# Second pass: reciprocal degrees from scaled identity blocks, first-chunk sums in another PSUM bank, and the hand-over from pass one reordered

A Trainium2 kernel in raw Bass, reviewed for correctness before it was run.

## The reference

~~~python
import numpy as np
import jax
import jax.numpy as jnp
def _softmax(x, axis=-1):
    return jax.nn.softmax(x, axis=axis)
def _gelu(x):
    return jax.nn.gelu(x, approximate=True)
def _silu(x):
    return jax.nn.silu(x)
def _sigmoid(x):
    return jax.nn.sigmoid(x)
def _layernorm(x, axis=-1, eps=1e-05):
    m = jnp.mean(x, axis=axis, keepdims=True)
    v = jnp.var(x, axis=axis, keepdims=True)
    return (x - m) / jnp.sqrt(v + eps)
def _scatter_add(tgt, idx, src, axis=0):
    return tgt.at[idx].add(src)
def _segment_sum(src, seg, n):
    return jax.ops.segment_sum(src, seg, n)
kernel_name = 'mk_gnn_resnorm_d2_gnn_r32_424d79'
def setup_inputs(seed: int=0):
    np.random.seed(seed)
    _w = jnp.asarray
    def _rec_inputs():
        import jax
        import jax.numpy as jnp
        _gk = jax.random.key(seed)
        x = -0.000202 + 1 * jax.random.normal(jax.random.fold_in(_gk, 1), (3125, 128), jnp.float32)
        src = jax.random.randint(jax.random.fold_in(_gk, 2), (100000,), 0, 3125, jnp.int32)
        dst = jnp.minimum((3125 * jax.random.uniform(jax.random.fold_in(_gk, 3), (100000,)) ** 2.0).astype(jnp.int32), 99999)
        _o = jnp.argsort(dst, stable=True)
        src = src[_o]
        dst = dst[_o]
        edge_type_9 = jax.random.randint(jax.random.fold_in(_gk, 13), (100000,), 0, 9, jnp.int32)
        return (x, src, dst, edge_type_9)
    x, src, dst, edge_type_9 = _rec_inputs()
    def _L0_gnn_setup():
        import jax, jax.numpy as jnp
        import numpy as np
        NUM_EDGE_TYPES = 8
        HIDDEN = 128
        N_NODES = 50000
        N_EDGES = 18750
        def _gru_cell(x, h, W_ih, W_hh, b_ih, b_hh):
            H = h.shape[-1]
            gi = x @ W_ih.T + b_ih
            gh = h @ W_hh.T + b_hh
            i_r, i_z, i_n = (gi[:, :H], gi[:, H:2 * H], gi[:, 2 * H:])
            h_r, h_z, h_n = (gh[:, :H], gh[:, H:2 * H], gh[:, 2 * H:])
            r = jax.nn.sigmoid(i_r + h_r)
            z = jax.nn.sigmoid(i_z + h_z)
            n = jnp.tanh(i_n + r * h_n)
            return (1.0 - z) * n + z * h
        key = jax.random.key(seed)
        ks = jax.random.split(key, 10)
        H = HIDDEN
        h = jax.random.normal(ks[0], (N_NODES, H), dtype=jnp.float32)
        edge_index = jax.random.randint(ks[1], (2, N_EDGES), 0, N_NODES, dtype=jnp.int32)
        edge_type = jax.random.randint(ks[2], (N_EDGES,), 0, NUM_EDGE_TYPES + 1, dtype=jnp.int32)
        s = 1.0 / np.sqrt(H)
        W_msg = jax.random.uniform(ks[3], (H, H), jnp.float32, -s, s)
        b_msg = jax.random.uniform(ks[4], (H,), jnp.float32, -s, s)
        edge_embed = jax.random.normal(ks[5], (NUM_EDGE_TYPES + 1, H), dtype=jnp.float32)
        W_ih = jax.random.uniform(ks[6], (3 * H, H), jnp.float32, -s, s)
        W_hh = jax.random.uniform(ks[7], (3 * H, H), jnp.float32, -s, s)
        b_ih = jax.random.uniform(ks[8], (3 * H,), jnp.float32, -s, s)
        b_hh = jax.random.uniform(ks[9], (3 * H,), jnp.float32, -s, s)
        return {'h': h, 'edge_index': edge_index, 'edge_type': edge_type, 'num_nodes': N_NODES, 'W_msg': W_msg, 'b_msg': b_msg, 'edge_embed': edge_embed, 'W_ih': W_ih, 'W_hh': W_hh, 'b_ih': b_ih, 'b_hh': b_hh}
    _L0_gnn_all = _L0_gnn_setup()
    _L0_gnn_in = {k: v for k, v in _L0_gnn_all.items() if k in ('W_msg', 'b_msg', 'edge_embed', 'W_ih', 'W_hh', 'b_ih', 'b_hh')}
    del _L0_gnn_all
    def _L1_gnn_setup():
        import jax, jax.numpy as jnp
        import numpy as np
        N_NODES = 10000
        N_EDGES = 20000
        IN, HID, OUT = (128, 256, 128)
        def _mean_agg(h, src, dst, n_nodes):
            summed = jax.ops.segment_sum(h[src], dst, num_segments=n_nodes)
            deg = jax.ops.segment_sum(jnp.ones_like(dst, dtype=h.dtype), dst, num_segments=n_nodes)
            return summed / jnp.maximum(deg, 1.0)[:, None]
        def _sage_layer(h, src, dst, w_self, w_neigh, b):
            neigh = _mean_agg(h, src, dst, h.shape[0])
            return h @ w_self + neigh @ w_neigh + b
        key = jax.random.key(seed)
        ks = jax.random.split(key, 8)
        scale_in = 1.0 / np.sqrt(IN)
        scale_hid = 1.0 / np.sqrt(HID)
        return {'x': jax.random.normal(ks[0], (N_NODES, IN), dtype=jnp.float32), 'w_self1': jax.random.normal(ks[1], (IN, HID), dtype=jnp.float32) * scale_in, 'w_neigh1': jax.random.normal(ks[2], (IN, HID), dtype=jnp.float32) * scale_in, 'b1': jnp.zeros((HID,), dtype=jnp.float32), 'w_self2': jax.random.normal(ks[3], (HID, OUT), dtype=jnp.float32) * scale_hid, 'w_neigh2': jax.random.normal(ks[4], (HID, OUT), dtype=jnp.float32) * scale_hid, 'b2': jnp.zeros((OUT,), dtype=jnp.float32), 'src': jax.random.randint(ks[5], (N_EDGES,), 0, N_NODES, dtype=jnp.int64 if jax.config.jax_enable_x64 else jnp.int32), 'dst': jax.random.randint(ks[6], (N_EDGES,), 0, N_NODES, dtype=jnp.int64 if jax.config.jax_enable_x64 else jnp.int32)}
    _L1_gnn_all = _L1_gnn_setup()
    _L1_gnn_in = {k: v for k, v in _L1_gnn_all.items() if k in ('w_self1', 'w_neigh1', 'b1', 'w_self2', 'w_neigh2', 'b2')}
    del _L1_gnn_all
    return {'x': x, 'src': src, 'dst': dst, 'edge_type_9': edge_type_9, 'L0_gnn_W_msg': _L0_gnn_in['W_msg'], 'L0_gnn_b_msg': _L0_gnn_in['b_msg'], 'L0_gnn_edge_embed': _L0_gnn_in['edge_embed'], 'L0_gnn_W_ih': _L0_gnn_in['W_ih'], 'L0_gnn_W_hh': _L0_gnn_in['W_hh'], 'L0_gnn_b_ih': _L0_gnn_in['b_ih'], 'L0_gnn_b_hh': _L0_gnn_in['b_hh'], 'L1_gnn_w_self1': _L1_gnn_in['w_self1'], 'L1_gnn_w_neigh1': _L1_gnn_in['w_neigh1'], 'L1_gnn_b1': _L1_gnn_in['b1'], 'L1_gnn_w_self2': _L1_gnn_in['w_self2'], 'L1_gnn_w_neigh2': _L1_gnn_in['w_neigh2'], 'L1_gnn_b2': _L1_gnn_in['b2']}
def reference(x, src, dst, edge_type_9, L0_gnn_W_msg, L0_gnn_b_msg, L0_gnn_edge_embed, L0_gnn_W_ih, L0_gnn_W_hh, L0_gnn_b_ih, L0_gnn_b_hh, L1_gnn_w_self1, L1_gnn_w_neigh1, L1_gnn_b1, L1_gnn_w_self2, L1_gnn_w_neigh2, L1_gnn_b2):
    import jax
    import jax.numpy as jnp
    def _L0_gnn_ref(h, edge_index, edge_type, num_nodes, W_msg, b_msg, edge_embed, W_ih, W_hh, b_ih, b_hh):
        import jax, jax.numpy as jnp
        import numpy as np
        NUM_EDGE_TYPES = 8
        HIDDEN = 128
        N_NODES = 50000
        N_EDGES = 18750
        def _gru_cell(x, h, W_ih, W_hh, b_ih, b_hh):
            H = h.shape[-1]
            gi = x @ W_ih.T + b_ih
            gh = h @ W_hh.T + b_hh
            i_r, i_z, i_n = (gi[:, :H], gi[:, H:2 * H], gi[:, 2 * H:])
            h_r, h_z, h_n = (gh[:, :H], gh[:, H:2 * H], gh[:, 2 * H:])
            r = jax.nn.sigmoid(i_r + h_r)
            z = jax.nn.sigmoid(i_z + h_z)
            n = jnp.tanh(i_n + r * h_n)
            return (1.0 - z) * n + z * h
        src = edge_index[0]
        dst = edge_index[1]
        src_h = h[src] @ W_msg.T + b_msg
        emb = edge_embed[jnp.clip(edge_type, 0, NUM_EDGE_TYPES)]
        msg = src_h + emb
        messages = jax.ops.segment_sum(msg, dst, num_segments=num_nodes)
        h_new = _gru_cell(messages, h[:num_nodes], W_ih, W_hh, b_ih, b_hh)
        result = jnp.zeros_like(h).at[:num_nodes].set(h_new)
        return result
    def _L1_gnn_ref(x, w_self1, w_neigh1, b1, w_self2, w_neigh2, b2, src, dst):
        import jax, jax.numpy as jnp
        import numpy as np
        N_NODES = 10000
        N_EDGES = 20000
        IN, HID, OUT = (128, 256, 128)
        def _mean_agg(h, src, dst, n_nodes):
            summed = jax.ops.segment_sum(h[src], dst, num_segments=n_nodes)
            deg = jax.ops.segment_sum(jnp.ones_like(dst, dtype=h.dtype), dst, num_segments=n_nodes)
            return summed / jnp.maximum(deg, 1.0)[:, None]
        def _sage_layer(h, src, dst, w_self, w_neigh, b):
            neigh = _mean_agg(h, src, dst, h.shape[0])
            return h @ w_self + neigh @ w_neigh + b
        h = _sage_layer(x, src, dst, w_self1, w_neigh1, b1)
        h = jax.nn.relu(h)
        h = _sage_layer(h, src, dst, w_self2, w_neigh2, b2)
        return h
    edge_index = jnp.stack([src, dst])
    x = _layernorm(x + _L0_gnn_ref(x, edge_index, edge_type_9, 3125, L0_gnn_W_msg, L0_gnn_b_msg, L0_gnn_edge_embed, L0_gnn_W_ih, L0_gnn_W_hh, L0_gnn_b_ih, L0_gnn_b_hh), axis=-1)
    x = _layernorm(x + _L1_gnn_ref(x, L1_gnn_w_self1, L1_gnn_w_neigh1, L1_gnn_b1, L1_gnn_w_self2, L1_gnn_w_neigh2, L1_gnn_b2, src, dst), axis=-1)
    return x
_drawn_inputs = setup_inputs
def setup_inputs(seed=0):
    import zlib
    import numpy as np
    out = dict(_drawn_inputs(seed))
    spreads = {'L1_gnn_b1': (0.0, 0.1), 'L1_gnn_b2': (0.0, 0.1)}
    factors = {'L0_gnn_b_ih': 7.566, 'L0_gnn_b_hh': 8.0}
    for name, (base, spread) in spreads.items():
        noise = np.random.default_rng([zlib.crc32(name.encode()), seed]).standard_normal(out[name].shape)
        drawn = base * np.exp(spread * noise) if base else spread * noise
        out[name] = jnp.asarray(drawn.astype(out[name].dtype))
    for name, factor in factors.items():
        out[name] = (out[name] * factor).astype(out[name].dtype)
    return out
~~~

## The kernel before

This version passed the check below.

Parts that the change does not touch are left out, as marked.

~~~python
import concourse.bass as bass
from concourse import mybir
from contextlib import ExitStack
N, E, F, H2, NTYPE = 3125, 100000, 128, 256, 9
P = 128
TILES = -(-N // P)
LAST = N - (TILES - 1) * P
LASTW = 64
DW = (TILES - 1) * P + LASTW
CHUNKS = -(-E // P)
FULL = E // P
TAIL = E - FULL * P
U = 6
V = U // 2
SHARES = ((0, 1), (2, 3), (4,))
LEAST = len(SHARES)
LAG = 3
DIVIDE = -(-(1 << 16) // U)
assert all(n * DIVIDE >> 16 == n // U for n in range(CHUNKS + U)) and (CHUNKS + U) * DIVIDE < 1 << 24
CP = CHUNKS + LEAST * U
DIGITS, GROUPS = 5, 5
SPAN = GROUPS * P
PAD_DST = 4000
CENTER = N // 2
NC = TILES // 4
PARTS = 3
CUTS = {"early": (0, 9, 18, TILES), "p1": (0, 5, 10, TILES), "p2": (0, 9, 18, TILES)}
SCRATCH = 2048
def graph_kernel(nc, x, xT, dst_c, dst_t, src_c, src_t, typ_c, typ_t, wmsgT, bmsg, embed, wihT, whhT,
# ... lines 30 to 32 left out
    ALU, ACT, AX = mybir.AluOpType, mybir.ActivationFunctionType, mybir.AxisListType
    SIZE = {fp32: 4, i32: 4, u32: 4, bf16: 2, fp16: 2}
# ... lines 35 to 54 left out
    AT = place([AT_at], "AT", [P, TILES, DW], bf16)
# ... lines 56 to 59 left out
    D = place(r, "D", [P, U, P], bf16)
# ... lines 61 to 79 left out
    S = place(r, "S", [P, U, SPAN], bf16)
# ... lines 81 to 85 left out
    T = place(r, "T", [P, CP, NTYPE], bf16)
# ... lines 87 to 141 left out
    with ctx:
        PS = ctx.enter_context(nc.psum_tensor("PS", [P, 8, 512], fp32))
        sems = {}
        def sem(name):
            if name not in sems:
                sems[name] = ctx.enter_context(nc.semaphore(name))
# ... lines 148 to 170 left out
        def general_rows(dve, v, general):
            def call(n):
                with dve.If(general):
                    if n == 0:
                        dve.wait_ge(sem("g_edges_in"), 96)
                        v.tensor_copy(g_dst[:, :], g_dst_i[:, :])
                        v.tensor_scalar(g_typ[:, :], g_typ_i[:, :], 0.0, float(NTYPE - 1), ALU.max, ALU.min).then_inc(sem("g_start"), 1)
                    else:
                        dve.wait_ge(sem("g_copied"), n)
                        v.memset(flag[:, 2:3], 0.0).then_inc(sem("g_start"), 1)
                    dve.wait_ge(sem("g_start"), n + 1)
                    with dve.Fori(0, CHUNKS) as c:
                        dve.wait_ge(sem("g_used"), c + n * CHUNKS)
                        v.tensor_scalar(g_onehot[:, :], g_iota[:, :], g_dst[:, ds(c, 1)], None, ALU.is_equal).then_inc(sem("g_onehot_set"), 1)
                        if n == 0:
                            v.tensor_scalar(g_rows[:, 0:NTYPE], g_iota[:, 0:NTYPE], g_typ[:, ds(c, 1)], None, ALU.is_equal).then_inc(sem("g_types_set"), 1)
                        else:
                            v.tensor_copy(g_idx[:, :], g_src[:, ds(c, 1)]).then_inc(sem("g_idx_set"), 1)
                with dve.Else():
                    dve.nop()
# ... lines 191 to 196 left out
        def _(sp):
# ... lines 198 to 218 left out
            with sp.Else():
                sp.nop()
            def pass1(q, w, cols, rows):
                if not isinstance(q, int) or q > 0:
                    sp.wait_ge(sem("p1_y"), q)
                sp.dma_start(slot[2][:, 0:cols], xT[:, ds(q * 512, cols)]).then_inc(sem("p1_xT_in"), 16)
                sp.wait_ge(sem("p1_x1"), q + 1)
                if rows == P:
                    sp.dma_start(x1_dram[ds(q * 512, 512), :].rearrange("(t p) f -> p t f", p=P),
                                 slot[5][:, :].rearrange("p (t f) -> p t f", f=F)).then_inc(sem("p1_x1_out"), 16)
                else:
                    sp.dma_start(x1_dram[ds(q * 512, LASTW), :], slot[5][0:LASTW, 0:F]).then_inc(sem("p1_x1_out"), 16)
            sp.wait_ge(sem("x_split"), NC + 1)
            with sp.Fori(0, NC) as q:
# ... lines 233 to 285 left out
        def _(pool):
# ... lines 287 to 297 left out
            g.memset(before[:, :], 1.0)
            g.memset(ident[:, :], 0.0).then_inc(sem("filled"), 1)
            pool.wait_ge(sem("filled"), 1)
            g.affine_select(out=before[:, :], in_=before[:, :], compare_op=ALU.is_gt, fill=0.0,
# ... lines 302 to 305 left out
            with pool.Fori(0, TILES) as t:
                lo = first_of_tile(pool, t)
                nb, st = batches_of_tile(pool, t)
                with pool.Fori(0, nb) as i:
                    c0 = first_chunk(lo, i)
                    k = st + i
                    for h in range(2):
                        half = slice(h * V, h * V + V)
                        pool.wait_ge(sem("dist_set"), k * 2 + (h + 1))
                        g.tensor_tensor(diff[:, half, :], iota_h[:, 0:P].unsqueeze(1).to_broadcast([P, V, P]),
                                        dst_f[:, ds(c0 + h * V, V)].unsqueeze(2).to_broadcast([P, V, P]), ALU.subtract).then_inc(sem("diff_set"), 1)
            pool.wait_ge(sem("tiles_summed"), TILES)
            g.memset(xp[:, TILES - 1, :, :], 0.0).then_inc(sem("xp_zeroed"), 1)
            pool.wait_ge(sem("digits_stored"), (TILES + 1) * DIGITS)
            g.memset(x1p[:, TILES - 1, :, :], 0.0).then_inc(sem("x1p_zeroed"), 1)
            general = is_general_after_flag(pool)
            with pool.If(general):
# ... lines 323 to 367 left out
        def _(dve):
# ... lines 369 to 424 left out
            def source_batch(c0, k):
                for u in range(U):
# ... lines 427 to 429 left out
                    v.tensor_scalar(S[:, u, :], iota_h[:, :], src_col[:, ds(c0 + u, 1)], src_w[:, ds(c0 + u, 1)],
                                    ALU.is_equal, ALU.mult).then_inc(sem("S_set"), 1)
            def source_rows(t, between):
                lo = first_of_tile(dve, t)
# ... lines 434 to 446 left out
            def x_rest(c):
                dve.wait_ge(sem("x_hi"), c + 1)
                rows, k = (P, 4) if c < NC else (LAST, 1)
                staged = xstage[0:rows, 4 * c:4 * c + k, :]
                v.tensor_tensor(staged, staged, xp[0:rows, 4 * c:4 * c + k, 0, :], ALU.subtract).then_inc(sem("x_rest"), 1)
            x_rest(0)
            for c in range(NC + 1):
                rows, k = (P, 4) if c < NC else (LAST, 1)
                if c < NC:
                    x_rest(c + 1)
                else:
                    dve.wait_ge(sem("xp_zeroed"), 1)
                rest = xstage[0:rows, 4 * c:4 * c + k, :]
                mid, low = (xp[0:rows, 4 * c:4 * c + k, n, :] for n in (1, 2))
                dve.wait_ge(sem("x_rest"), c + 1)
                v.tensor_copy(mid, rest).then_inc(sem("x_mid"), 1)
# ... lines 463 to 467 left out
            v.tensor_reduce(verdict[:, :], count[:, :, :], AX.XY, ALU.add).then_inc(sem("verdict_set"), 1)
            dve.wait_ge(sem("verdict_sum"), 1)
            then(v.tensor_scalar(flag[:, 0:1], PS[0:1, 7, 0:1], float(E), None, ALU.not_equal))
            v.tensor_copy(flag_i[:, 0:1], flag[:, 0:1]).then_inc(sem("flag_set"), 1)
            general = is_general_after_flag(dve)
            calls = general_rows(dve, v, general)
            calls(0)
            calls(1)
            dve.wait_ge(sem("types_ready"), 1)
            then(v.tensor_reduce(ideg[:, :], Cn[:, 0:TILES, :], AX.X, ALU.add))
            then(v.tensor_scalar(ideg[:, :], ideg[:, :], 1.0, None, ALU.max))
            then(v.reciprocal(ideg[:, :], ideg[:, :]))
            def pass1(q, w, last):
                rows, k = (LASTW, 1) if last else (P, 4)
                sT, mT, x_, rr, zz, tt, nn = (slot[n][:, 0:w] for n in range(7))
                dve.wait_ge(sem("p1_m_sum"), q + 1)
                v.tensor_copy(mT, PS[:, 3, 0:w]).then_inc(sem("p1_m"), 1)
                dve.wait_ge(sem("p1_gates"), q + 1)
                dve.wait_ge(sem("p1_r"), q + 1)
                dve.wait_ge(sem("p1_x1_out"), 16 * q)
                dve.wait_ge(sem("p1_low"), q)
                v.scalar_tensor_tensor(out=tt, in0=PS[:, 7, 0:w], scalar=gate_b[:, 5:6], in1=rr, op0=ALU.add, op1=ALU.mult).then_inc(sem("p1_t"), 1)
                dve.wait_ge(sem("p1_t"), 2 * q + 1)
                v.tensor_tensor(tt, tt, PS[:, 6, 0:w], ALU.add).then_inc(sem("p1_t"), 1)
                dve.wait_ge(sem("p1_n"), q + 1)
                v.tensor_tensor(rr, x_, nn, ALU.subtract).then_inc(sem("p1_e"), 1)
                v.tensor_tensor(tt, x_, nn, ALU.add).then_inc(sem("p1_e"), 1)
                dve.wait_ge(sem("p1_e"), 3 * q + 1)
                v.tensor_tensor(zz, zz, rr, ALU.mult).then_inc(sem("p1_e"), 1)
                dve.wait_ge(sem("p1_e"), 3 * q + 3)
                v.tensor_tensor(zz, zz, tt, ALU.add).then_inc(sem("p1_y"), 1)
                dve.wait_ge(sem("p1_yT"), q + 1)
                norm("p1", q, rows, k, lambda n: PS[0:rows, 3, n * F:(n + 1) * F], slot[5], "p1_x1")
            def norm(name, q, rows, k, row_of, to, done, par=None):
                for n in range(k):
                    ins = v.bn_stats(stats[0:rows, n, :], row_of(n))
# ... lines 504 to 508 left out
                    ins = v.bn_aggr(meanvar[0:rows, n, :], stats[0:rows, n, :])
                ins.then_inc(sem(f"{name}_norm"), 1)
                dve.wait_ge(sem(f"{name}_sd"), q + 1)
                v.reciprocal(rstd[0:rows, 0:k], sd[0:rows, 0:k]).then_inc(sem(f"{name}_norm"), 1)
                dve.wait_ge(sem(f"{name}_norm"), 3 * q + 3)
                for n in range(k):
                    ins = v.tensor_scalar(to[0:rows, n * F:(n + 1) * F], row_of(n), meanvar[0:rows, n, 0:1],
                                          rstd[0:rows, n:n + 1], ALU.subtract, ALU.mult)
                ins.then_inc(sem(done), 1)
            with dve.Fori(0, NC) as q:
                pass1(q, 512, False)
            pass1(NC, LASTW, True)
            dve.wait_ge(sem("p1_x1"), NC + 1)
            dve.wait_ge(sem("p1_hi"), NC + 1)
            dve.wait_ge(sem("p1_low"), NC + 1)
            dve.wait_ge(sem("p1_yT"), NC + 1)
            v.memset(stats[:, 0, 0:1], 0.0).then_inc(sem("p1_done"), 1)
            calls(2)
            def mean_neighbours(q, w):
                nT, dg = slot[0][:, 0:w], slot[7][:, 0:w]
                dve.wait_ge(sem("p2_deg_sum"), q + 1)
                v.tensor_scalar(dg, PS[:, 5, 0:w], 1.0, None, ALU.max).then_inc(sem("p2_deg"), 1)
                dve.wait_ge(sem("p2_deg"), 2 * q + 1)
                v.reciprocal(dg, dg).then_inc(sem("p2_deg"), 1)
                dve.wait_ge(sem("p2_deg"), 2 * q + 2)
                dve.wait_ge(sem("p2_agg"), q + 1)
                dve.wait_ge(sem("p2_low"), q)
                v.tensor_tensor(nT, PS[:, 0, 0:w], dg, ALU.mult).then_inc(sem("p2_n"), 1)
            def residual(q, last):
                rows, k = (LASTW, 1) if last else (P, 4)
                dve.wait_ge(sem("p2_y_sum"), q + 1)
                dve.wait_ge(sem("p2_res_out"), 16 * q)
                v.tensor_tensor(slot[5][0:rows, 0:k * F].rearrange("p (t f) -> p t f", f=F),
                                PS[0:rows, 4, 0:k * F].rearrange("p (t f) -> p t f", f=F),
                                b2_b[0:rows, :].unsqueeze(1).to_broadcast([rows, k, F]), ALU.add).then_inc(sem("p2_res"), 1)
            mean_neighbours(0, 512)
            with dve.Fori(1, NC) as q:
                residual(q - 1, False)
                mean_neighbours(q, 512)
            residual(NC - 1, False)
            mean_neighbours(NC, LASTW)
            residual(NC, True)
            dve.wait_ge(sem("p2_low"), NC + 1)
            dve.wait_ge(sem("p2_res"), NC + 1)
            dve.wait_ge(sem("p2_y_out"), 16 * (NC + 1))
            dve.wait_ge(sem("p2_res_out"), 16 * (NC + 1))
            v.memset(stats[:, 0, 0:1], 0.0).then_inc(sem("p2_done"), 1)
            calls(3)
            def pass3(q, par, last):
                rows, k = (LAST, 1) if last else (P, 4)
                total = slot[4 + par][0:rows, 0:k * F]
                dve.wait_ge(sem("p3_agg"), q + 1)
                dve.wait_ge(sem("p3_out"), q)
                v.tensor_reduce(total.rearrange("p (t f) -> p t f", f=F),
                                PS[0:rows, 4 * par:4 * par + k, 0:PARTS * F].rearrange("p t (s f) -> p t f s", s=PARTS),
                                AX.X, ALU.add).then_inc(sem("p3_sum"), 1)
                dve.wait_ge(sem("p3_sum"), 3 * q + 1)
                dve.wait_ge(sem(f"p3_in{par}"), (q - par) * 16 + 32)
                for n in range(k):
                    cols = slice(n * F, (n + 1) * F)
                    ins = v.scalar_tensor_tensor(out=total[:, cols], in0=total[:, cols], scalar=ideg[0:rows, ds(4 * q + n, 1)],
                                                 in1=slot[par][0:rows, cols], op0=ALU.mult, op1=ALU.add)
                ins.then_inc(sem("p3_sum"), 1)
                dve.wait_ge(sem("p3_sum"), 3 * q + 2)
# ... lines 573 to 582 left out
        def _(pe):
# ... lines 584 to 592 left out
            def count_tile(t, par):
# ... lines 594 to 598 left out
                with pe.Fori(0, nb) as i:
                    k = st + i
                    for u in range(U):
# ... lines 602 to 607 left out
                        mm(PS[:, 2 * par + 1, 0:P], rows, S[:, u, 512:SPAN], start=False, stop=False)
                        mm(PS[:, 2 * par + 1, P:P + NTYPE], rows, T_now[:, u, :], start=False, stop=False).then_inc(sem("items_done"), 1)
                mm(PS[:, 2 * par, :], zero[:, :], zeros, start=False, stop=True)
                mm(PS[:, 2 * par + 1, 0:P + NTYPE], zero[:, :], zeros_b, start=False, stop=True).then_inc(sem("tiles_summed"), 1)
            def turn_tile(t):
                pe.wait_ge(sem("packed_out"), t + 1)
# ... lines 614 to 638 left out
            pe.wait_ge(sem("verdict_set"), 1)
            mm(PS[0:1, 7, 0:1], ones[:, 0:1], verdict[:, :], start=True, stop=True).then_inc(sem("verdict_sum"), 1)
            early_share(2).then_inc(sem("early_sums"), 1)
            general = is_general_after_flag(pe)
            def general_sum(n, width):
                with pe.If(general):
                    per = 4 * F // width * width if n else 512
                    banks = 1 if n == 0 else 7
                    pe.wait_ge(sem("g_start"), n + 1)
                    for b in range(banks):
                        mm(PS[:, b, :], zero[:, :], zeros, start=True, stop=False)
                    with pe.Fori(0, CHUNKS) as c:
                        pe.wait_ge(sem("g_onehot_set"), c + n * CHUNKS + 1)
                        if n == 0:
                            pe.wait_ge(sem("g_types_set"), c + 1)
                        else:
                            pe.wait_ge(sem("g_rows_in"), (c + (n - 1) * CHUNKS) * 16 + 16)
                        for t in range(TILES):
                            where = PS[:, 0, t * NTYPE:(t + 1) * NTYPE] if n == 0 else PS[:, t // 4, (t % 4) * F:(t % 4 + 1) * F]
                            ins = mm(where, g_onehot[:, t * P:(t + 1) * P], g_rows[:, 0:width], start=False, stop=False)
                        ins.then_inc(sem("g_used"), 1)
                    for b in range(banks):
                        ins = mm(PS[:, b, :], zero[:, :], zeros, start=False, stop=True)
                    ins.then_inc(sem("g_summed"), 1)
                    pe.wait_ge(sem("g_copied"), n + 1)
                with pe.Else():
                    pe.nop()
            general_sum(0, NTYPE)
            general_sum(1, F)
            def agg_staged(name, q, w):
                pe.wait_ge(sem(f"{name}_sum_staged"), q + 1)
                for n in range(-(-w // P)):
                    rows = min(P, w - n * P)
                    ins = nc.tensor.transpose(PS[:, 0, n * P:n * P + rows], g_stage[0:rows, n, :], ident[0:rows, 0:rows])
                ins.then_inc(sem(f"{name}_agg"), 1)
            def agg_share(name, parts, q, w, share):
                with pe.If(general):
                    if share == 2:
                        agg_staged(name, q, w)
                    else:
                        pe.nop()
                with pe.Else():
                    for j in range(CUTS[name][share], CUTS[name][share + 1]):
                        for s in range(PARTS):
                            ins = mm(PS[:, 0, 0:w], parts[:, j, s, :], AT[:, j, ds(q * 512, w)],
                                     start=(j == 0 and s == 0), stop=(j == TILES - 1 and s == PARTS - 1))
                    if share == 2:
                        ins.then_inc(sem(f"{name}_agg"), 1)
                pe.nop()
            def turn_types(name, q, w):
                pe.wait_ge(sem(f"{name}_types_staged"), q + 1)
                for n in range(-(-w // P)):
                    rows = min(P, w - n * P)
                    ins = nc.tensor.transpose(PS[0:NTYPE, 2, n * P:n * P + rows], c_stage[0:rows, n, :], ident[0:rows, 0:rows])
                ins.then_inc(sem(f"{name}_typeT"), 1)
            def messages(q, w):
                pe.wait_ge(sem("p1_s"), q + 1)
                pe.wait_ge(sem("p1_c"), q + 1)
                pe.wait_ge(sem("p1_x1"), q)
                mm(PS[:, 3, 0:w], wmsg_s[:, :], slot[0][:, 0:w], start=True, stop=False)
                mm(PS[:, 3, 0:w], emb_b[:, :], slot[7][0:NTYPE, 0:w], start=False, stop=True).then_inc(sem("p1_m_sum"), 1)
            def gates(q, w):
                pe.wait_ge(sem("p1_m"), q + 1)
                pe.wait_ge(sem("p1_xT_in"), 16 * (q + 1))
                m, x_ = slot[1][:, 0:w], slot[2][:, 0:w]
                for g in range(2):
                    mm(PS[:, 4 + g, 0:w], wih_s[:, g, :], m, start=True, stop=False)
                    mm(PS[:, 4 + g, 0:w], whh_s[:, g, :], x_, start=False, stop=True).then_inc(sem("p1_gate"), 1)
                mm(PS[:, 7, 0:w], whh_s[:, 2, :], x_, start=True, stop=True)
                mm(PS[:, 6, 0:w], wih_s[:, 2, :], m, start=True, stop=True).then_inc(sem("p1_gates"), 1)
            def rows_back(q, w):
                pe.wait_ge(sem("p1_y"), q + 1)
                for n in range(-(-w // P)):
                    rows = min(P, w - n * P)
                    ins = nc.tensor.transpose(PS[0:rows, 3, n * P:(n + 1) * P], slot[4][:, n * P:n * P + rows], ident[:, :])
                ins.then_inc(sem("p1_yT"), 1)
            def agg(name, parts, q, w, between):
                if not isinstance(q, int) or q > 0:
                    pe.wait_ge(sem("p1_s" if name == "p1" else "p2_n"), q)
                for share in range(3):
                    agg_share(name, parts, q, w, share)
                    between[share]()
            pe.wait_ge(sem("digits_stored"), (TILES + 1) * DIGITS)
            pe.wait_ge(sem("types_ready"), 1)
            turn_types("p1", 0, 512)
            with pe.If(general):
                agg_staged("p1", 0, 512)
            with pe.Else():
                mm(PS[:, 1, 0:16], zero[:, :], zero[:, 0:16], start=True, stop=True).then_inc(sem("p1_agg"), 1)
            pe.nop()
            def p1_step(q, w, wprev):
                agg("p1", xp, q, w, [lambda: messages(q - 1, wprev), lambda: gates(q - 1, wprev),
                                     lambda: rows_back(q - 1, wprev)])
                pe.wait_ge(sem("p1_c"), q)
                turn_types("p1", q, w)
            with pe.Fori(1, NC) as q:
                p1_step(q, 512, 512)
            def p2_first(j0, j1):
                pe.wait_ge(sem("p1_low"), -(-j1 // 4))
                with pe.If(general):
                    pe.nop()
                with pe.Else():
                    for j in range(j0, j1):
                        for s in range(PARTS):
                            mm(PS[:, 0, :], x1p[:, j, s, :], AT[:, j, 0:512], start=(j == 0 and s == 0), stop=False)
                pe.nop()
            agg("p1", xp, NC, LASTW, [lambda: messages(NC - 1, 512), lambda: gates(NC - 1, 512), lambda: None])
            pe.wait_ge(sem("p1_c"), NC)
            turn_types("p1", NC, LASTW)
            pe.wait_ge(sem("p1_s"), NC + 1)
            p2_first(0, 11)
            rows_back(NC - 1, 512)
            p2_first(11, 16)
            messages(NC, LASTW)
            gates(NC, LASTW)
            p2_first(16, 20)
            rows_back(NC, LASTW)
            p2_first(20, TILES - 1)
            pe.wait_ge(sem("p1_done"), 1)
            general_sum(2, F)
            def chunk_inputs(q, w):
                pe.wait_ge(sem("p2_c"), q)
                pe.wait_ge(sem("p2_x1c"), q)
                turn_types("p2", q, w)
                pe.wait_ge(sem("p2_x1_in"), 16 * (q + 1))
                for n in range(-(-w // P)):
                    rows = min(P, w - n * P)
                    ins = nc.tensor.transpose(PS[:, 1, n * P:n * P + rows], slot[2][0:rows, n * F:(n + 1) * F], ident[0:rows, 0:rows])
                ins.then_inc(sem("p2_x1T"), 1)
            def degrees(q, w):
                pe.wait_ge(sem("p2_c"), q + 1)
                mm(PS[:, 5, 0:w], ones[0:NTYPE, :], slot[7][0:NTYPE, 0:w], start=True, stop=True).then_inc(sem("p2_deg_sum"), 1)
            def hidden(q, w):
                pe.wait_ge(sem("p2_n"), q + 1)
                pe.wait_ge(sem("p2_x1c"), q + 1)
                pe.wait_ge(sem("p2_h"), 2 * q)
                for a in range(2):
                    mm(PS[:, 6 + a, 0:w], ws1[:, a, :], slot[3][:, 0:w], start=True, stop=False)
                    mm(PS[:, 6 + a, 0:w], wn1[:, a, :], slot[0][:, 0:w], start=False, stop=True).then_inc(sem("p2_h_sum"), 1)
            def second(q, w):
                pe.wait_ge(sem("p2_h"), 2 * (q + 1))
                pe.wait_ge(sem("p2_yf"), q)
                pe.wait_ge(sem("p2_res"), q)
                hid = [slot[1], slot[6]]
                for n in range(-(-w // P)):
                    rows = min(P, w - n * P)
                    for bank, wt in ((3, wn2), (4, ws2)):
                        for a in range(2):
                            ins = mm(PS[0:rows, bank, n * F:(n + 1) * F], hid[a][:, n * P:n * P + rows], wt[:, a, :],
                                     start=(a == 0), stop=(a == 1))
                ins.then_inc(sem("p2_y_sum"), 1)
            pe.wait_ge(sem("p1_low"), NC + 1)
            chunk_inputs(0, 512)
            with pe.If(general):
                agg_staged("p2", 0, 512)
            with pe.Else():
                for s in range(PARTS):
                    ins = mm(PS[:, 0, :], x1p[:, TILES - 1, s, :], AT[:, TILES - 1, 0:512], start=False, stop=(s == PARTS - 1))
                ins.then_inc(sem("p2_agg"), 1)
            pe.nop()
            degrees(0, 512)
            def p2_step(q, w):
                def one():
                    hidden(q - 1, 512)
                    chunk_inputs(q, w)
                def two():
                    second(q - 1, 512)
                    degrees(q, w)
                agg("p2", x1p, q, w, [one, two, lambda: None])
            with pe.Fori(1, NC) as q:
                p2_step(q, 512)
            p2_step(NC, LASTW)
            def p3_first(n, j0, j1):
                pe.wait_ge(sem("p2_low"), -(-j1 // 4))
                with pe.If(general):
                    pe.nop()
                with pe.Else():
                    for j in range(j0, j1):
                        mm(PS[:, n, 0:PARTS * F], AT[:, j, n * P:n * P + P], xp[:, j, :, :].rearrange("p s f -> p (s f)"),
                           start=(j == 0), stop=False)
                pe.nop()
            pe.wait_ge(sem("p2_x1c"), NC + 1)
            p3_first(1, 0, 20)
            hidden(NC, LASTW)
            pe.wait_ge(sem("p2_c"), NC + 1)
            p3_first(2, 0, 20)
            second(NC, LASTW)
            p3_first(0, 0, 20)
            pe.wait_ge(sem("p2_yf"), NC + 1)
            p3_first(3, 0, 20)
            begun = 20
            pe.wait_ge(sem("p2_done"), 1)
            general_sum(3, F)
            def rows_staged(n, rows, q, par, done):
                mm(PS[0:rows, 4 * par + n, 0:F], ident[:, 0:rows], g_sum[:, ds(4 * q + n, 1), :].rearrange("p a f -> p (a f)"), start=True, stop=True)
                ins = mm(PS[0:rows, 4 * par + n, F:PARTS * F], zero[:, 0:rows], zero[:, 0:1].to_broadcast([P, (PARTS - 1) * F]), start=True, stop=True)
                if done:
                    ins.then_inc(sem("p3_agg"), 1)
            def agg_rows(q, par, last):
                if not isinstance(q, int) or q >= 2:
                    pe.wait_ge(sem("p3_out"), q - 1)
                tiles = [(0, LAST)] if last else [(n, P) for n in range(4)]
                with pe.If(general):
                    for n, rows in tiles:
# ... lines 843 to 867 left out
        def _(act):
# ... lines 869 to 880 left out
            def dest_rows(t, between):
                nb, st = batches_of_tile(act, t)
                act.wait_ge(sem("dist_set"), st * 2 + 2)
                a.activation(off_now[:, :], tile_off[:, ds(t, 1)], ACT.Copy).then_inc(sem("off_set"), 1)
                act.wait_ge(sem("off_set"), t + 1)
                for i in range(LEAST - 1):
# ... lines 887 to 891 left out
            def packed_out(t, par):
# ... lines 893 to 895 left out
                a.activation(packed[:, 512:SPAN], PS[:, 2 * par + 1, 0:P], ACT.Copy)
                a.activation(Cn[:, ds(t, 1), :].rearrange("p a k -> p (a k)"), PS[:, 2 * par + 1, P:P + NTYPE], ACT.Copy).then_inc(sem("packed_out"), 1)
            def packedT_in(t):
                act.wait_ge(sem("turned"), t + 1)
                act.wait_ge(sem("digits_taken"), t * DIGITS)
                a.activation(packedT[:, 0:512], PS[:, 4, :], ACT.Copy)
                a.activation(packedT[:, 512:SPAN], PS[:, 5, 0:P], ACT.Copy).then_inc(sem("packedT_in"), 1)
            def store_digits(t, w, some=range(DIGITS)):
                for f in some:
                    act.wait_ge(sem("digits_taken"), t * DIGITS + f + 1)
                    a.activation(AT[:, GROUPS * f:GROUPS * f + GROUPS, ds(t * P, w)],
                                 digits[:, f, :].rearrange("p (g m) -> p g m", g=GROUPS)[:, :, 0:w], ACT.Copy,
                                 accum_out=count[:, ds(t, 1), f:f + 1].rearrange("p a b -> p (a b)")).then_inc(sem("digits_stored"), 1)
            act.sem_inc(sem("digits_stored"), DIGITS)
            act.sem_inc(sem("dist_set"), 2)
# ... lines 911 to 926 left out
            for c in range(NC + 1):
                rows, k = (P, 4) if c < NC else (LAST, 1)
                act.wait_ge(sem(f"x_in{c}"), 16)
                if c == NC:
                    act.wait_ge(sem("xp_zeroed"), 1)
                a.activation(xp[0:rows, 4 * c:4 * c + k, 0, :], xstage[0:rows, 4 * c:4 * c + k, :], ACT.Copy).then_inc(sem("x_hi"), 1)
            store_digits(TILES - 3, P)
            packedT_in(TILES - 2)
# ... lines 935 to 952 left out
            act.wait_ge(sem("packed_out"), TILES)
            a.activation(sd[:, 0:1], eps[:, :], ACT.Copy).then_inc(sem("types_ready"), 1)
            general_out(1)
            def sqrt_var(name, q, rows, k):
                act.wait_ge(sem(f"{name}_norm"), 3 * q + 2)
                a.activation(sd[0:rows, 0:k], meanvar[0:rows, 0:k, 1:2].rearrange("p t a -> p (t a)"), ACT.Sqrt, bias=eps[0:rows, :]).then_inc(sem(f"{name}_sd"), 1)
            def high_parts(name, target, full, rest, q, last):
                rows, k = (LASTW, 1) if last else (P, 4)
                if last:
                    act.wait_ge(sem("x1p_zeroed" if name == "p1" else "xp_zeroed"), 1)
                a.activation(target[0:rows, ds(4 * q, k), 0, :], full[0:rows, 0:k * F].rearrange("p (t f) -> p t f", f=F), ACT.Copy).then_inc(sem(f"{name}_hi"), 1)
                act.wait_ge(sem(f"{name}_rest"), q + 1)
                a.activation(target[0:rows, ds(4 * q, k), 1, :], rest[0:rows, 0:k * F].rearrange("p (t f) -> p t f", f=F), ACT.Copy).then_inc(sem(f"{name}_mid"), 1)
            def stage_types(name, q):
                a.activation(c_stage[:, :, :], Cn[:, ds(4 * q, 4), :], ACT.Copy).then_inc(sem(f"{name}_types_staged"), 1)
            def stage_sums(name, q):
                settle(act, "act_settled")
                with act.If(general):
                    a.activation(g_stage[:, :, :], g_sum[:, ds(4 * q, 4), :], ACT.Copy).then_inc(sem(f"{name}_sum_staged"), 1)
                with act.Else():
                    act.nop()
            def sums_out(q, w):
                act.wait_ge(sem("p1_agg"), q + 1)
                act.wait_ge(sem("p1_m_sum"), q)
                a.activation(slot[0][:, 0:w], PS[:, 0, 0:w], ACT.Copy).then_inc(sem("p1_s"), 1)
                act.wait_ge(sem("p1_typeT"), q + 1)
                if not isinstance(q, int) or q < NC:
                    stage_sums("p1", q + 1)
                    stage_types("p1", q + 1)
                a.activation(slot[7][0:NTYPE, 0:w], PS[0:NTYPE, 2, 0:w], ACT.Copy).then_inc(sem("p1_c"), 1)
            def gate_functions(q, w):
                act.wait_ge(sem("p1_gates"), q + 1)
                act.wait_ge(sem("p1_y"), q)
# ... lines 986 to 991 left out
            def normed(q, last):
                sqrt_var("p1", q, LASTW if last else P, 1 if last else 4)
                act.wait_ge(sem("p1_x1"), q + 1)
                high_parts("p1", x1p, slot[5], slot[6], q, last)
            act.wait_ge(sem("x_split"), NC + 1)
            stage_sums("p1", 0)
            stage_types("p1", 0)
            sums_out(0, 512)
            with act.Fori(1, NC) as q:
                gate_functions(q - 1, 512)
                sums_out(q, 512)
                normed(q - 1, False)
            sums_out(NC, LASTW)
            gate_functions(NC - 1, 512)
            normed(NC - 1, False)
            gate_functions(NC, LASTW)
            normed(NC, True)
            act.wait_ge(sem("p1_done"), 1)
            general_out(2)
            def inputs_out(q, w):
                act.wait_ge(sem("p2_typeT"), q + 1)
                if not isinstance(q, int) or q < NC:
                    stage_types("p2", q + 1)
                act.wait_ge(sem("p2_n"), q)
                a.activation(slot[7][0:NTYPE, 0:w], PS[0:NTYPE, 2, 0:w], ACT.Copy).then_inc(sem("p2_c"), 1)
                act.wait_ge(sem("p2_x1T"), q + 1)
                act.wait_ge(sem("p2_h_sum"), 2 * q)
                a.activation(slot[3][:, 0:w], PS[:, 1, 0:w], ACT.Copy).then_inc(sem("p2_x1c"), 1)
            def relu_rows(q, w):
                act.wait_ge(sem("p2_y_sum"), q)
                for n, sl in enumerate((slot[1], slot[6])):
                    act.wait_ge(sem("p2_h_sum"), 2 * q + n + 1)
                    a.activation(sl[:, 0:w], PS[:, 6 + n, 0:w], ACT.Relu, bias=b1_s[:, n:n + 1]).then_inc(sem("p2_h"), 1)
            def second_out(q, last):
                rows, k = (LASTW, 1) if last else (P, 4)
                act.wait_ge(sem("p2_y_sum"), q + 1)
                act.wait_ge(sem("p2_y_out"), 16 * q)
                act.wait_ge(sem("p2_low"), q)
                a.activation(slot[4][0:rows, 0:k * F], PS[0:rows, 3, 0:k * F], ACT.Copy).then_inc(sem("p2_yf"), 1)
                act.wait_ge(sem("p2_yf"), q + 1)
                high_parts("p2", xp, slot[4], slot[0], q, last)
            stage_types("p2", 0)
            stage_sums("p2", 0)
            inputs_out(0, 512)
            with act.Fori(1, NC) as q:
                relu_rows(q - 1, 512)
                stage_sums("p2", q)
                inputs_out(q, 512)
                second_out(q - 1, False)
            relu_rows(NC - 1, 512)
            stage_sums("p2", NC)
            inputs_out(NC, LASTW)
            second_out(NC - 1, False)
            relu_rows(NC, LASTW)
            second_out(NC, True)
            act.wait_ge(sem("p2_done"), 1)
            general_out(3)
            with act.Fori(0, NC) as q:
                sqrt_var("p3", q, P, 4)
            sqrt_var("p3", NC, LAST, 1)
def kernel(**inputs):
    import numpy as np
    import concourse.bacc as bacc
    from concourse.bass_utils import run_bass_kernel_spmd
    nc = bacc.Bacc("TRN2", target_bir_lowering=False, num_devices=1, dynamic_dma_scratch_size=SCRATCH)
# ... lines 1057 to 1069 left out
    args = [nc.dram_tensor(k, v.shape, mybir.dt.from_np(v.dtype), kind="ExternalInput").ap() for k, v in arrays.items()]
    fp32 = mybir.dt.float32
    scratch = [nc.dram_tensor(k, (DW, F), fp32, kind="Internal").ap() for k in ("x1_rows", "y_rows", "res_rows")]
    out = nc.dram_tensor("out_rows", (N, F), fp32, kind="ExternalOutput").ap()
# ... lines 1074 to 1076 left out
~~~

## The change

The second pass no longer stages, transposes and sums edge-type counts to get degrees. VectorE scales `ident` by columns of the already computed `ideg`, and one matmul with `ones` spreads 1/degree over all partitions in bank 5. The first chunk's neighbour sums move from bank 0 to bank 1, so `p2_first` can run in the gaps of the last pass-one chunk, and chunk 0's transposed rows go through bank 2. ScalarE runs `gate_functions(NC - 1, 512)` before `sums_out(NC, LASTW)`, so the last full chunk's gates do not wait for the longer PE stretch.

~~~diff
--- before.py
+++ after.py
@@ -476,8 +476,15 @@
             dve.wait_ge(sem("types_ready"), 1)
             then(v.tensor_reduce(ideg[:, :], Cn[:, 0:TILES, :], AX.X, ALU.add))
             then(v.tensor_scalar(ideg[:, :], ideg[:, :], 1.0, None, ALU.max))
             then(v.reciprocal(ideg[:, :], ideg[:, :]))
+            def inverse_degrees(q, w):
+                if not isinstance(q, int) or q > 0:
+                    dve.wait_ge(sem("p2_deg_sum"), q)
+                for n in range(-(-w // P)):
+                    cols = min(P, w - n * P)
+                    ins = v.tensor_scalar(slot[7][:, n * P:n * P + cols], ident[:, 0:cols], ideg[:, ds(4 * q + n, 1)], None, ALU.mult)
+                ins.then_inc(sem("p2_diagonals"), 1)
             def pass1(q, w, last):
                 rows, k = (LASTW, 1) if last else (P, 4)
                 sT, mT, x_, rr, zz, tt, nn = (slot[n][:, 0:w] for n in range(7))
                 dve.wait_ge(sem("p1_m_sum"), q + 1)
@@ -517,24 +524,23 @@
                 ins.then_inc(sem(done), 1)
             with dve.Fori(0, NC) as q:
                 pass1(q, 512, False)
             pass1(NC, LASTW, True)
+            inverse_degrees(0, 512)
             dve.wait_ge(sem("p1_x1"), NC + 1)
             dve.wait_ge(sem("p1_hi"), NC + 1)
             dve.wait_ge(sem("p1_low"), NC + 1)
             dve.wait_ge(sem("p1_yT"), NC + 1)
             v.memset(stats[:, 0, 0:1], 0.0).then_inc(sem("p1_done"), 1)
             calls(2)
             def mean_neighbours(q, w):
-                nT, dg = slot[0][:, 0:w], slot[7][:, 0:w]
+                nT = slot[0][:, 0:w]
                 dve.wait_ge(sem("p2_deg_sum"), q + 1)
-                v.tensor_scalar(dg, PS[:, 5, 0:w], 1.0, None, ALU.max).then_inc(sem("p2_deg"), 1)
-                dve.wait_ge(sem("p2_deg"), 2 * q + 1)
-                v.reciprocal(dg, dg).then_inc(sem("p2_deg"), 1)
-                dve.wait_ge(sem("p2_deg"), 2 * q + 2)
+                dve.wait_ge(sem("p2_low"), q)
+                v.tensor_copy(nT, PS[:, 5, 0:w]).then_inc(sem("p2_deg"), 1)
+                dve.wait_ge(sem("p2_deg"), q + 1)
                 dve.wait_ge(sem("p2_agg"), q + 1)
-                dve.wait_ge(sem("p2_low"), q)
-                v.tensor_tensor(nT, PS[:, 0, 0:w], dg, ALU.mult).then_inc(sem("p2_n"), 1)
+                v.tensor_tensor(nT, nT, PS[:, 1 if isinstance(q, int) and q == 0 else 0, 0:w], ALU.mult).then_inc(sem("p2_n"), 1)
             def residual(q, last):
                 rows, k = (LASTW, 1) if last else (P, 4)
                 dve.wait_ge(sem("p2_y_sum"), q + 1)
                 dve.wait_ge(sem("p2_res_out"), 16 * q)
@@ -542,10 +548,12 @@
                                 PS[0:rows, 4, 0:k * F].rearrange("p (t f) -> p t f", f=F),
                                 b2_b[0:rows, :].unsqueeze(1).to_broadcast([rows, k, F]), ALU.add).then_inc(sem("p2_res"), 1)
             mean_neighbours(0, 512)
             with dve.Fori(1, NC) as q:
+                inverse_degrees(q, 512)
                 residual(q - 1, False)
                 mean_neighbours(q, 512)
+            inverse_degrees(NC, LASTW)
             residual(NC - 1, False)
             mean_neighbours(NC, LASTW)
             residual(NC, True)
             dve.wait_ge(sem("p2_low"), NC + 1)
@@ -664,13 +672,13 @@
                 with pe.Else():
                     pe.nop()
             general_sum(0, NTYPE)
             general_sum(1, F)
-            def agg_staged(name, q, w):
+            def agg_staged(name, q, w, bank=0):
                 pe.wait_ge(sem(f"{name}_sum_staged"), q + 1)
                 for n in range(-(-w // P)):
                     rows = min(P, w - n * P)
-                    ins = nc.tensor.transpose(PS[:, 0, n * P:n * P + rows], g_stage[0:rows, n, :], ident[0:rows, 0:rows])
+                    ins = nc.tensor.transpose(PS[:, bank, n * P:n * P + rows], g_stage[0:rows, n, :], ident[0:rows, 0:rows])
                 ins.then_inc(sem(f"{name}_agg"), 1)
             def agg_share(name, parts, q, w, share):
                 with pe.If(general):
                     if share == 2:
@@ -712,10 +720,12 @@
                     rows = min(P, w - n * P)
                     ins = nc.tensor.transpose(PS[0:rows, 3, n * P:(n + 1) * P], slot[4][:, n * P:n * P + rows], ident[:, :])
                 ins.then_inc(sem("p1_yT"), 1)
             def agg(name, parts, q, w, between):
-                if not isinstance(q, int) or q > 0:
-                    pe.wait_ge(sem("p1_s" if name == "p1" else "p2_n"), q)
+                if name == "p1":
+                    pe.wait_ge(sem("p1_s"), q)
+                elif not isinstance(q, int) or q > 1:
+                    pe.wait_ge(sem("p2_n"), q)
                 for share in range(3):
                     agg_share(name, parts, q, w, share)
                     between[share]()
             pe.wait_ge(sem("digits_stored"), (TILES + 1) * DIGITS)
@@ -739,36 +749,45 @@
                     pe.nop()
                 with pe.Else():
                     for j in range(j0, j1):
                         for s in range(PARTS):
-                            mm(PS[:, 0, :], x1p[:, j, s, :], AT[:, j, 0:512], start=(j == 0 and s == 0), stop=False)
+                            mm(PS[:, 1, :], x1p[:, j, s, :], AT[:, j, 0:512], start=(j == 0 and s == 0), stop=False)
                 pe.nop()
-            agg("p1", xp, NC, LASTW, [lambda: messages(NC - 1, 512), lambda: gates(NC - 1, 512), lambda: None])
+            def messages_first():
+                p2_first(0, 5)
+                messages(NC - 1, 512)
+                p2_first(5, 6)
+            def gates_first():
+                gates(NC - 1, 512)
+                p2_first(6, 13)
+            agg("p1", xp, NC, LASTW, [messages_first, gates_first, lambda: None])
             pe.wait_ge(sem("p1_c"), NC)
             turn_types("p1", NC, LASTW)
-            pe.wait_ge(sem("p1_s"), NC + 1)
-            p2_first(0, 11)
             rows_back(NC - 1, 512)
-            p2_first(11, 16)
+            p2_first(13, 18)
             messages(NC, LASTW)
+            p2_first(18, 19)
             gates(NC, LASTW)
-            p2_first(16, 20)
+            p2_first(19, 20)
             rows_back(NC, LASTW)
             p2_first(20, TILES - 1)
             pe.wait_ge(sem("p1_done"), 1)
             general_sum(2, F)
             def chunk_inputs(q, w):
-                pe.wait_ge(sem("p2_c"), q)
-                pe.wait_ge(sem("p2_x1c"), q)
-                turn_types("p2", q, w)
+                bank = 2 if isinstance(q, int) and q == 0 else 1
+                if bank == 1:
+                    pe.wait_ge(sem("p2_n"), q)
+                    pe.wait_ge(sem("p2_x1c"), q)
                 pe.wait_ge(sem("p2_x1_in"), 16 * (q + 1))
                 for n in range(-(-w // P)):
                     rows = min(P, w - n * P)
-                    ins = nc.tensor.transpose(PS[:, 1, n * P:n * P + rows], slot[2][0:rows, n * F:(n + 1) * F], ident[0:rows, 0:rows])
+                    ins = nc.tensor.transpose(PS[:, bank, n * P:n * P + rows], slot[2][0:rows, n * F:(n + 1) * F], ident[0:rows, 0:rows])
                 ins.then_inc(sem("p2_x1T"), 1)
             def degrees(q, w):
-                pe.wait_ge(sem("p2_c"), q + 1)
-                mm(PS[:, 5, 0:w], ones[0:NTYPE, :], slot[7][0:NTYPE, 0:w], start=True, stop=True).then_inc(sem("p2_deg_sum"), 1)
+                pe.wait_ge(sem("p2_diagonals"), q + 1)
+                if not isinstance(q, int) or q > 0:
+                    pe.wait_ge(sem("p2_n"), q)
+                mm(PS[:, 5, 0:w], ones[:, :], slot[7][:, 0:w], start=True, stop=True).then_inc(sem("p2_deg_sum"), 1)
             def hidden(q, w):
                 pe.wait_ge(sem("p2_n"), q + 1)
                 pe.wait_ge(sem("p2_x1c"), q + 1)
                 pe.wait_ge(sem("p2_h"), 2 * q)
@@ -787,26 +806,27 @@
                             ins = mm(PS[0:rows, bank, n * F:(n + 1) * F], hid[a][:, n * P:n * P + rows], wt[:, a, :],
                                      start=(a == 0), stop=(a == 1))
                 ins.then_inc(sem("p2_y_sum"), 1)
             pe.wait_ge(sem("p1_low"), NC + 1)
-            chunk_inputs(0, 512)
             with pe.If(general):
-                agg_staged("p2", 0, 512)
+                agg_staged("p2", 0, 512, 1)
             with pe.Else():
                 for s in range(PARTS):
-                    ins = mm(PS[:, 0, :], x1p[:, TILES - 1, s, :], AT[:, TILES - 1, 0:512], start=False, stop=(s == PARTS - 1))
+                    ins = mm(PS[:, 1, :], x1p[:, TILES - 1, s, :], AT[:, TILES - 1, 0:512], start=False, stop=(s == PARTS - 1))
                 ins.then_inc(sem("p2_agg"), 1)
             pe.nop()
             degrees(0, 512)
+            chunk_inputs(0, 512)
             def p2_step(q, w):
                 def one():
                     hidden(q - 1, 512)
                     chunk_inputs(q, w)
                 def two():
                     second(q - 1, 512)
                     degrees(q, w)
                 agg("p2", x1p, q, w, [one, two, lambda: None])
-            with pe.Fori(1, NC) as q:
+            p2_step(1, 512)
+            with pe.Fori(2, NC) as q:
                 p2_step(q, 512)
             p2_step(NC, LASTW)
             def p3_first(n, j0, j1):
                 pe.wait_ge(sem("p2_low"), -(-j1 // 4))
@@ -819,9 +839,8 @@
                 pe.nop()
             pe.wait_ge(sem("p2_x1c"), NC + 1)
             p3_first(1, 0, 20)
             hidden(NC, LASTW)
-            pe.wait_ge(sem("p2_c"), NC + 1)
             p3_first(2, 0, 20)
             second(NC, LASTW)
             p3_first(0, 0, 20)
             pe.wait_ge(sem("p2_yf"), NC + 1)
@@ -1000,24 +1019,19 @@
             with act.Fori(1, NC) as q:
                 gate_functions(q - 1, 512)
                 sums_out(q, 512)
                 normed(q - 1, False)
+            gate_functions(NC - 1, 512)
             sums_out(NC, LASTW)
-            gate_functions(NC - 1, 512)
             normed(NC - 1, False)
             gate_functions(NC, LASTW)
             normed(NC, True)
             act.wait_ge(sem("p1_done"), 1)
             general_out(2)
             def inputs_out(q, w):
-                act.wait_ge(sem("p2_typeT"), q + 1)
-                if not isinstance(q, int) or q < NC:
-                    stage_types("p2", q + 1)
-                act.wait_ge(sem("p2_n"), q)
-                a.activation(slot[7][0:NTYPE, 0:w], PS[0:NTYPE, 2, 0:w], ACT.Copy).then_inc(sem("p2_c"), 1)
                 act.wait_ge(sem("p2_x1T"), q + 1)
                 act.wait_ge(sem("p2_h_sum"), 2 * q)
-                a.activation(slot[3][:, 0:w], PS[:, 1, 0:w], ACT.Copy).then_inc(sem("p2_x1c"), 1)
+                a.activation(slot[3][:, 0:w], PS[:, 2 if isinstance(q, int) and q == 0 else 1, 0:w], ACT.Copy).then_inc(sem("p2_x1c"), 1)
             def relu_rows(q, w):
                 act.wait_ge(sem("p2_y_sum"), q)
                 for n, sl in enumerate((slot[1], slot[6])):
                     act.wait_ge(sem("p2_h_sum"), 2 * q + n + 1)
@@ -1029,9 +1043,8 @@
                 act.wait_ge(sem("p2_low"), q)
                 a.activation(slot[4][0:rows, 0:k * F], PS[0:rows, 3, 0:k * F], ACT.Copy).then_inc(sem("p2_yf"), 1)
                 act.wait_ge(sem("p2_yf"), q + 1)
                 high_parts("p2", xp, slot[4], slot[0], q, last)
-            stage_types("p2", 0)
             stage_sums("p2", 0)
             inputs_out(0, 512)
             with act.Fori(1, NC) as q:
                 relu_rows(q - 1, 512)
~~~

## The check

The check is the build for the chip, then a run in the instruction-level simulator with its race detector on. The run must end, and the outputs must be finite and agree with the reference within bounds. The ways it can end:

A. it passes
B. a data race: two accesses to the same memory (SBUF, PSUM or DRAM) that nothing orders, a PSUM bank conflict among them
C. a semaphore race: a wait that different increments can meet, or an increment or clear that is not ordered with a wait and can change what the wait sees
D. deadlock or hang: instructions wait on each other for ever, whether the build finds the cycle, the simulator stops, or the run times out
E. NaN or inf turns up in an output or on the way
F. wrong values: finite, but they differ from the reference by more than the check allows
G. a read of memory that was never written or still holds another tile's data, or an access out of bounds
H. the build refuses the kernel: no space, an operand or instruction that the hardware rules do not allow, or a check of the builder such as low-precision accumulation
I. the chip stops the program with an error

## The review, before the run

Sizes: TILES = 25, NC = 6, chunks 0..6, last width 64.

**Hand-over order (deadlock), the least trusted place.** PE now waits on `p1_low` inside the last `agg`.
- `p2_first(0,5)` and `(5,6)` need `p1_low` 2, and `(6,13)` needs 4. ScalarE's loop runs `normed(0..4)`, so none of these depends on later PE work.
- `gates(5)` needs `p1_m` 6, which needs only `messages(5)` and the end of VectorE's chunk 4.
- ScalarE then runs `gate_functions(5)`, which needs `p1_gates` 6. It runs `sums_out(6)` next, which needs `p1_agg` 7 and `p1_typeT` 7. PE issues both before `rows_back(5)`.
- `rows_back(5)` needs `p1_y` 6, which needs `gate_functions(5)` and not `sums_out(6)`.
- `(13,18)`, `(18,19)` and `(19,20)` need `p1_low` 5. `(20,24)` needs 6, that is `normed(5)`, which follows `rows_back(5)`. No cycle.
- The ranges cover 0..23 once each, and tile 24 follows after `p1_low` 7.

**Bank 1.** In pass one only PE writes it. The group opens with `start=(j == 0 and s == 0)` over all 512 columns; groups interleaved with it use other banks. By the Trainium skill's PSUM page a start clears bits only in its own bank and quadrants, so the partial sum survives. VectorE reads the bank in `mean_neighbours(0)`. `chunk_inputs(1)` overwrites it after `p2_n` 1. Later chunks wait for `p2_x1c` q. `p3_first(1)` follows `p2_x1c` 7.

**Bank 0.** `agg("p2", …, 1)` skips `p2_n`, because chunk 0 is no longer there. Its last reader is ScalarE's `sums_out(6)`, and PE waited for `p1_s` 7 in `messages(6)`. From q = 2 on, `p2_n` q covers the read of chunk q-1. This is why q = 1 is peeled from the loop.

**Bank 2.** `chunk_inputs(0)` follows `p1_c` 7, awaited in `messages(6)`. ScalarE picks bank 2 only for integer q = 0, matching PE. `p3_first(2)` follows `p2_x1c` 7, so dropping the `p2_c` wait is sound.

**Bank 5.** ScalarE's z-gate read precedes `p1_n`, hence `p1_done`, which PE awaits before `degrees(0)`. Later writes wait for `p2_n` q, after VectorE's copy of the previous degrees.

**slot[7].** The last pass-one reader is `messages(6)`, and `pass1(6)` has waited for `p1_m_sum` 7 before `inverse_degrees(0)` writes. Rewrites for q wait for `p2_deg_sum` q, after PE's read. PE reads after `p2_diagonals` q+1. All 128 partitions are written.

**slot[0].** The `p2_low` wait now stands before the first write, `tensor_copy(nT, …)`. The in-place multiply waits for `p2_deg` q+1, with one increment per chunk.

**Second-pass order.** VectorE issues `inverse_degrees(q)` before `residual(q-1)`. PE issues `second(q-1)` before `degrees(q)`. `mean_neighbours(q)` then needs `p2_low` q, reached through `second_out(q-1)`; that follows `inputs_out(q)`, fed by `chunk_inputs(q)` earlier in the same PE step. No cycle, and the last chunk follows the same order.

**Dropped semaphores.** `p2_c`, `p2_typeT` and `p2_types_staged` lose their visible waits along with their increments. The old `p2_n` wait in `inputs_out` protected slot[7]; slot[3] stays covered by `p2_h_sum` 2q.

**Values.** `ones.T @ diag(ideg)` puts ideg[p, 4q+n] in column n·128+p, the node order of `AT`. Empty nodes give 1 through the earlier max, including the 75 unused rows of tile 24. `ideg` already serves pass three by partition and is finished by `then(...)`. `ident` is ordered through earlier PE transposes.

**Operand rules.** The new multiply has one PSUM input, within the one-PSUM-input limit on VectorE in the Trainium skill's PSUM page. Each output fits a bank.

The remaining doubt is hidden code: an unseen wait on a removed semaphore, an unseen use of slot[7], or incomplete initialisation of `ones` beyond the rows used before. The general path now keeps slot[7] live over `calls(2)`, but with these inputs it should not be taken.

Chances: A 86%, B 4%, C 1%, D 4%, E 1%, F 2%, G 1%, H 1%, I 0%.

Forecast: A

## The result

The version passed the check.

## Which parts matter

Each of these was run through the same check:

- the change without its part at lines 760 to 796 (from `pe.wait_ge(sem("p2_c"), q)`) of the kernel before: deadlocked ("DeadlockException: Deadlock detected! / simulate(): machine quiescent with 21 timeline(s) still parked — deadlock: /   core 0 I-2358: parked on SemWait { wait: SyncWait { sync_type: semaphore, id: 187, ant_name: Some("p2_deg_sum"), wait_mode: sem_ge_imm, wait_value: Some(1), wait_reg: None }, receive_overhead_ns: 11 }")

## Why

**What the left-out run shows.** Leaving out the part at lines 760 to 796 restores the old `chunk_inputs` and `degrees`, and puts `chunk_inputs(0, 512)` ahead of the last tile of the first-chunk sum, which also goes back to bank 0.

- On PE, `chunk_inputs(0, 512)` stands before `degrees(0, 512)`, the first place that increments `p2_deg_sum`. The old `chunk_inputs` calls `turn_types("p2", q, w)`, which waits for `p2_types_staged` 1.
- On ScalarE, the change removed `stage_types("p2", 0)`, and no printed line still raises that count.
- On VectorE, `mean_neighbours(0, 512)` comes after `calls(2)` and waits for `p2_deg_sum` 1.

So VectorE waits for `degrees(0)`, and by the code PE never gets past the wait in `turn_types` before it. The old `degrees` would also wait for `p2_c` 1, which has lost its increment. The printed timeline agrees: it is parked on `p2_deg_sum` with value 1. The message names neither the engine nor the other 20 timelines, so PE's place is read from the code. Read with the code, the run shows that PE's waits must leave together with ScalarE's increments; it does not test the points below.

**Hand-over.** `p2_first` waits with `pe.wait_ge(sem("p1_low"), -(-j1 // 4))`. Up to j1 = 20 that is at most 5, which `normed(4)` in ScalarE's loop makes possible. Only `p2_first(20, TILES - 1)` asks for 6, and it stands after `rows_back(NC - 1, 512)`. Had a range past 20 stood before that `rows_back`, PE would wait for `normed(5)`. That needs VectorE's norm of chunk 5, which needs `p1_yT` 6 from the `rows_back` still ahead on PE: a deadlock (not run).

**Banks.** The first-chunk sum stays open in bank 1 while other groups use banks 0 and 2 to 7. A start in another bank does not clear its bits. VectorE reads bank 1 in `mean_neighbours(0)`, and `chunk_inputs(1)` overwrites it only after `pe.wait_ge(sem("p2_n"), q)`. Without that wait, `hidden(0)`'s own `p2_n` wait just before it on PE would still order the two (not run). Bank 0 needs no `p2_n` for chunk 1, because its last reader, `sums_out(6)`, is covered by `p1_s` 7 in `messages(6)`.

**slot[0].** The first write is now `v.tensor_copy(nT, PS[:, 5, 0:w])`, and `dve.wait_ge(sem("p2_low"), q)` moved ahead of it. In its old place the copy could overwrite the `rest` data that `high_parts("p2", …, slot[0], …)` still uses (not run). The in-place multiply waits for `p2_deg` q+1, one increment per chunk.

**slot[7] and bank 5.** `inverse_degrees(q)` rewrites the blocks only after `p2_deg_sum` q, so PE has read the previous ones. `degrees(q)` writes bank 5 after `p2_diagonals` q+1 and `p2_n` q, which follows VectorE's copy.

**Values.** Column n·128+p of the product holds ideg[p, 4q+n]. The other terms are zero times finite numbers, since `ideg` went through the max with 1.

**Not settled.** The lines left out could hold further uses of `slot[7]` or the definition of `ones`; the pass shows only that they did no harm here. With these inputs the general path was probably not taken, so `agg_staged("p2", 0, 512, 1)` and the blocks kept over `calls(2)` are untested by the evidence shown.

## On a chip

The pass does not show a time gain on a chip, nor how closely the fp32 products with `ones` carry 1/degree there; nothing shown covers either. The Trainium skill's PSUM page says the chip does not arbitrate two engines on one bank and quadrant but reports an error, so safety rests on the semaphore order read from the code for banks 0, 1, 2 and 5.

## The review in hindsight

The forecast was right. Two steps stand out. The first was to follow `p1_low` through the hand-over with numbers and find that only `(20,24)` needs `normed(5)`, and that it comes after `rows_back(5)`. The second was the line that `p2_c`, `p2_typeT` and `p2_types_staged` "lose their visible waits along with their increments". The left-out run bears out that second step: with the waits put back and the increments still gone, the machine stops.

One link was thin. That "none of these depends on later PE work" was concluded from ScalarE's loop alone. Each `normed(q)` also needs VectorE's norm of chunk q, which waits for `p1_yT` q+1. For `normed(4)`, the last in that loop, that comes from `rows_back(4)` in PE's last loop trip, ahead of the final pass-one `agg`, so the conclusion stands, but this step was not written out.

The place named as deserving the least trust was the hand-over; no run shown probes it apart from the pass itself. The doubts about lines left out were stated as doubts and did not sway the letter.

## What to carry to other kernels

When a stage is removed, search every engine for both halves of each of its semaphores: a wait left behind for a count that is no longer reached stops the engine, and the wait reported may be on another semaphore further down the chain, as in the run above. When later work is moved into an earlier stretch of one engine's order, turn each new wait into a count and trace that count back to see that none of it comes from something later on the same engine. When a computation starts writing a buffer earlier than before, check that the wait guarding that buffer has moved with the first write.
